# A change to a kernel

A Trainium2 kernel in Tile. Each change is traced through the code before it is run; then its result is given, and at the end why.

## The inputs

The reference program's inputs, by name, type and shape:

~~~text
L0_attn_x: float32 [1, 2048, 512]
L0_attn_Wq: float32 [2048, 512]
L0_attn_Wk: float32 [512, 512]
L0_attn_Wv: float32 [512, 512]
L0_attn_Wo: float32 [512, 2048]
L0_ffn_w_cls: float32 [64, 512]
L0_ffn_bias: float32 [64]
L0_ffn_w_gate_up: float32 [32, 512, 512]
L0_ffn_w_down: float32 [32, 256, 512]
~~~

## The kernel

This version passes the check below.

~~~python
from contextlib import ExitStack
import concourse.bass as bass
import concourse.tile as tile
from concourse import mybir
from concourse.bass import ts
from concourse.masks import make_identity
from concourse._compat import with_exitstack
F32 = mybir.dt.float32
I32 = mybir.dt.int32
BF16 = mybir.dt.bfloat16
AF = mybir.ActivationFunctionType
ALU = mybir.AluOpType
AX = mybir.AxisListType
PSUM = bass.MemoryType.PSUM
DRAM = bass.MemoryType.DRAM
P = 128
S = 2048
D = 512
H = 16
G = 4
R = H // G
HD = 128
SB = 512
NSB = S // SB
NC = SB // P
KD = D // P
E = 32
EZ = 64
TOPK = 8
CAP = 256
Q = 4
NQ = E // Q
SL = P // Q
C2 = SL + P
NCOL = 2 * E
FI = 256
NU = 10
AHEAD_W = 5
SCALE = 1.5
BIG = 16384.0
NONE = 4096
LISTED = S // P - 2
NS = (SL + P) * NCOL
XW = D + E
XR = S + P
@with_exitstack
def linattn_moe(
    ctx: ExitStack,
    tc: tile.TileContext,
    x: bass.AP,
    wqT: bass.AP,
    wkT: bass.AP,
    wvT: bass.AP,
    woT: bass.AP,
    wcT: bass.AP,
    bias: bass.AP,
    wgu: bass.AP,
    wdn: bass.AP,
    cosT: bass.AP,
    sinT: bass.AP,
    out: bass.AP,
):
    nc = tc.nc
    dram = ctx.enter_context(tc.tile_pool(name="dram", bufs=1, space=DRAM))
    const = ctx.enter_context(tc.tile_pool(name="const", bufs=1))
    rows = dram.tile([XR, XW], F32, name="rows")
    slots = [dram.tile([NS, 1], I32, name=f"slots{k}") for k in range(TOPK)]
    ident = const.tile([P, P], F32, name="ident")
    make_identity(nc, ident)
    causal = const.tile([P, P], F32, name="causal")
    nc.gpsimd.memset(causal, 1.0)
    nc.gpsimd.affine_select(
        out=causal, in_=causal, compare_op=ALU.is_ge, fill=0.0, base=0,
        pattern=[[1, P]], channel_multiplier=-1,
    )
    before = const.tile([P, P], F32, name="before")
    nc.gpsimd.memset(before, 1.0)
    nc.gpsimd.affine_select(
        out=before, in_=before, compare_op=ALU.is_gt, fill=0.0, base=0,
        pattern=[[1, P]], channel_multiplier=-1,
    )
    ones = const.tile([P, P], F32, name="ones")
    nc.gpsimd.memset(ones, 1.0)
    mhalf = const.tile([P, NC], F32, name="mhalf")
    nc.gpsimd.memset(mhalf, -0.5)
    off_e = const.tile([P, E], F32, name="off_e")
    nc.gpsimd.iota(off_e, pattern=[[-1, E]], base=int(BIG), channel_multiplier=0,
                   allow_small_or_imprecise_dtypes=True)
    places = const.tile([P, SL], F32, name="places")
    nc.gpsimd.iota(places, pattern=[[1, SL]], base=0, channel_multiplier=0,
                   allow_small_or_imprecise_dtypes=True)
    tok2 = const.tile([P, S // P, 2], BF16, name="tok2")
    nc.gpsimd.iota(tok2[:, :, 0], pattern=[[0, S // P]], base=0, channel_multiplier=1,
                   allow_small_or_imprecise_dtypes=True)
    nc.gpsimd.iota(tok2[:, :, 1], pattern=[[1, S // P]], base=-NONE // P, channel_multiplier=0,
                   allow_small_or_imprecise_dtypes=True)
    held = const.tile([P, NQ, 2], F32, name="held")
    nc.gpsimd.memset(held, 0.0)
    nobody_f = const.tile([P, NQ], F32, name="nobody_f")
    nc.gpsimd.iota(nobody_f, pattern=[[0, NQ]], base=S, channel_multiplier=1,
                   allow_small_or_imprecise_dtypes=True)
    ranks = const.tile([P, E], F32, name="ranks")
    nc.gpsimd.iota(ranks, pattern=[[1, NQ], [NQ, Q]], base=0, channel_multiplier=0,
                   allow_small_or_imprecise_dtypes=True)
    rank_b = const.tile([P, NQ], F32, name="rank_b")
    for j in range(Q):
        nc.gpsimd.iota(rank_b[ts(j, SL)], pattern=[[1, NQ]], base=NQ * j, channel_multiplier=0,
                       allow_small_or_imprecise_dtypes=True)
    number = const.tile([P, 1], F32, name="number")
    nc.gpsimd.iota(number, pattern=[[0, 1]], base=0, channel_multiplier=1,
                   allow_small_or_imprecise_dtypes=True)
    own = const.tile([2 * E, E], F32, name="own")
    nc.gpsimd.tensor_tensor(own, ident[: 2 * E, :E], ident[: 2 * E, E : 2 * E], ALU.add)
    placed = const.tile([2 * E, 2 * E], F32, name="placed")
    nc.gpsimd.memset(placed, 0.0)
    rank = const.tile([P, E], F32, name="rank")
    eids = const.tile([P, E], I32, name="eids")
    bits = const.tile([P, E // 2], F32, name="bits")
    nc.gpsimd.memset(bits[:, 0:1], 1.0)
    for i in (1, 2, 4, 8):
        nc.gpsimd.tensor_scalar(bits[:, i : 2 * i], bits[:, :i], float(2 ** i), None, ALU.mult)
    mine = const.tile([P, Q], F32, name="mine")
    nc.gpsimd.memset(mine, 0.0)
    for j in range(Q):
        nc.gpsimd.memset(mine[ts(j, SL), j : j + 1], 1.0)
    tok = const.tile([P, S // P], I32, name="tok")
    nc.gpsimd.iota(tok, pattern=[[P, S // P]], base=0, channel_multiplier=1)
    selcum = const.tile([P, E], F32, name="selcum")
    nc.gpsimd.memset(selcum, 0.0)
    bias_r = const.tile([P, EZ], F32, name="bias_r")
    wc = const.tile([P, KD, EZ], F32, name="wc")
    idx = const.tile([P, 2 * E], I32, name="idx")
    idx_m_f = const.tile([P, NQ], F32, name="idx_m_f")
    ai_last = const.tile([P, TOPK], I32, name="ai_last")
    flags = const.tile([P, 4], I32, name="flags")
    slots_v = [t.rearrange("(p j) o -> p (j o)", j=NCOL) for t in slots]
    units = ctx.enter_context(tc.tile_pool(name="units", bufs=NU))
    weights = {}
    more_units = []
    def load_pair(i):
        home = units if i % 5 < 3 else more_units[0]
        tag = "unit" if home is units else "more"
        vs = [nc.values_load(eids[0:1, n : n + 1], engines=[mybir.EngineType.SP], min_val=0, max_val=E - 1,
                             skip_runtime_bounds_check_because="places hold a permutation of the experts")
              for n in (2 * i, 2 * i + 1)]
        for n, v in zip((2 * i, 2 * i + 1), vs):
            gu = home.tile([P, KD, 2, FI // P, P], F32, tag=tag, name=f"gu_{n}")
            nc.sync.dma_start(out=gu.rearrange("p k a c f -> p k (a c f)"),
                              in_=wgu[bass.ds(v, 1)].rearrange("e (k p) f -> p (e k) f", p=P))
            weights[n] = gu
        dn = home.tile([P, 2, FI // P, D], F32, tag=tag, name=f"dn_{i}")
        for j, v in enumerate(vs):
            nc.sync.dma_start(out=dn[:, j], in_=wdn[bass.ds(v, 1)].rearrange("e (k p) f -> p (e k) f", p=P))
            weights[2 * i + j] = weights[2 * i + j], dn[:, j]
    def list_further(ch, ai):
        for k in range(TOPK):
            nc.gpsimd.indirect_dma_start(
                out=slots[k][:, :],
                out_offset=bass.IndirectOffsetOnAxis(ap=ai[:, k : k + 1], axis=0),
                in_=tok[:, ch : ch + 1],
                in_offset=None,
                bounds_check=NS - 1,
                oob_is_err=False,
            )
    with ExitStack() as ph:
        wts = ph.enter_context(tc.tile_pool(name="wts", bufs=1))
        blk = ph.enter_context(tc.tile_pool(name="blk", bufs=2))
        xnp = ph.enter_context(tc.tile_pool(name="xnp", bufs=1))
        qkp = ph.enter_context(tc.tile_pool(name="qkp", bufs=2))
        vap = ph.enter_context(tc.tile_pool(name="vap", bufs=NC))
        otp = ph.enter_context(tc.tile_pool(name="otp", bufs=G))
        stp = ph.enter_context(tc.tile_pool(name="stp", bufs=2))
        tmp = ph.enter_context(tc.tile_pool(name="tmp", bufs=2))
        sml = ph.enter_context(tc.tile_pool(name="sml", bufs=2))
        p_tr = ph.enter_context(tc.tile_pool(name="p_tr", bufs=2, space=PSUM))
        p_pj = ph.enter_context(tc.tile_pool(name="p_pj", bufs=2, space=PSUM))
        p_sc = ph.enter_context(tc.tile_pool(name="p_sc", bufs=1, space=PSUM))
        p_o = ph.enter_context(tc.tile_pool(name="p_o", bufs=2, space=PSUM))
        p_ms = ph.enter_context(tc.tile_pool(name="p_ms", bufs=1, space=PSUM))
        def load_block(sb):
            xs = blk.tile([P, NC, D], F32, tag="xs", name=f"xs_{sb}")
            if sb == 0:
                for c in range(NC):
                    nc.sync.dma_start(out=xs[:, c, :], in_=x[ts(c, P), :])
                first_weights()
            else:
                nc.sync.dma_start(out=xs, in_=x[ts(sb, SB), :].rearrange("(c p) d -> p c d", p=P))
            cs = blk.tile([P, SB], F32, tag="cs", name=f"cs_{sb}")
            nc.sync.dma_start(out=cs, in_=cosT[:, ts(sb, SB)])
            sn = blk.tile([P, SB], F32, tag="sn", name=f"sn_{sb}")
            nc.sync.dma_start(out=sn, in_=sinT[:, ts(sb, SB)])
            return xs, cs, sn
        wk = units.tile([P, KD, G * HD], F32, tag="unit", name="wk")
        wv = units.tile([P, KD, G * HD], F32, tag="unit", name="wv")
        wq = [units.tile([P, KD, R * HD], F32, tag="unit", name=f"wq_{g}") for g in range(G)]
        wo = [units.tile([P, R, D], F32, tag="unit", name=f"wo_{g}") for g in range(G)]
        def first_weights():
            nc.sync.dma_start(out=wk, in_=wkT.rearrange("(k p) o -> p k o", p=P))
            nc.sync.dma_start(out=wq[0], in_=wqT[:, ts(0, R * HD)].rearrange("(k p) o -> p k o", p=P))
        blocks = {0: load_block(0)}
        nc.sync.dma_start(out=wv, in_=wvT.rearrange("(k p) o -> p k o", p=P))
        for g in range(1, G):
            nc.sync.dma_start(out=wq[g], in_=wqT[:, ts(g, R * HD)].rearrange("(k p) o -> p k o", p=P))
        for g in range(G):
            nc.sync.dma_start(out=wo[g], in_=woT[ts(g, R * HD), :].rearrange("(h p) o -> p h o", p=P))
        nc.sync.dma_start(out=wc, in_=wcT.rearrange("(k p) o -> p k o", p=P))
        nc.sync.dma_start(out=bias_r, in_=bias.to_broadcast([P, EZ]))
        def rstd_of(var, n, name):
            v = sml.tile([P, n], F32, tag=f"lnv{n}", name=f"lnv_{name}")
            nc.vector.tensor_scalar(v, var, 1e-5, None, ALU.add)
            r = sml.tile([P, n], F32, tag=f"lnr{n}", name=f"lnr_{name}")
            rstd_of.last = nc.gpsimd.tensor_tensor(r, v, mhalf[:, :n], ALU.pow)
            return r
        def norm_block(sb):
            xs, _, _ = blocks[sb]
            mv = sml.tile([P, NC, 2], F32, tag="mv4", name=f"mv_{sb}")
            for c in range(NC):
                st = sml.tile([P, 6], F32, tag="st", name=f"st_{sb}_{c}")
                nc.vector.bn_stats(st, xs[:, c, :])
                nc.vector.bn_aggr(mv[:, c, :], st)
            rstd = rstd_of(mv[:, :, 1], NC, f"{sb}")
            xT = xnp.tile([P, KD, SB], F32, tag="xT", name=f"xT_{sb}")
            for c in range(NC):
                xn = tmp.tile([P, D], F32, tag="row", name=f"xn_{sb}_{c}")
                nc.vector.tensor_scalar(
                    xn, xs[:, c, :], mv[:, c, 0:1], rstd[:, c : c + 1], ALU.subtract, ALU.mult
                )
                pt = p_tr.tile([P, KD, P], F32, tag="tr", name=f"pxt_{sb}_{c}")
                for k in range(KD):
                    nc.tensor.transpose(pt[:, k, :], xn[:, ts(k, P)], ident)
                nc.scalar.copy(xT[:, :, ts(c, P)], pt)
            return xT
        def values(sb, c, xT):
            pv = p_pj.tile([P, G, HD], F32, tag="pj", name=f"pv_{sb}_{c}")
            pvf = pv.rearrange("p g d -> p (g d)")
            for k in range(KD):
                nc.tensor.matmul(pvf, lhsT=xT[:, k, ts(c, P)], rhs=wv[:, k, :],
                                 start=(k == 0), stop=(k == KD - 1))
            va = vap.tile([P, G, HD + 1], F32, tag="va", name=f"va_{sb}_{c}")
            nc.gpsimd.memset(va[:, :, HD : HD + 1], 1.0)
            nc.scalar.copy(va[:, :, :HD], pv)
            return va
        def rope_feature(dst, ps, sb, name):
            _, cs, sn = blocks[sb]
            b = tmp.tile([P, SB], F32, tag="rb", name=f"rb_{name}")
            hh = HD // 2
            nc.vector.tensor_tensor(dst, ps, cs, ALU.mult)
            nc.vector.tensor_tensor(b[:hh], ps[hh:], sn[hh:], ALU.mult)
            nc.vector.tensor_tensor(b[hh:], ps[:hh], sn[:hh], ALU.mult)
            nc.vector.tensor_tensor(dst, dst, b, ALU.add)
            nc.vector.tensor_scalar(b, dst, 0.0, None, ALU.min)
            nc.scalar.activation(b, b, AF.Exp)
            nc.vector.scalar_tensor_tensor(dst, dst, 0.0, b, ALU.max, ALU.add)
        def project(sb, g, xT):
            kT = qkp.tile([P, SB], F32, tag="kT", name=f"kT_{sb}_{g}")
            pk = p_pj.tile([P, SB], F32, tag="pj", name=f"pk_{sb}_{g}")
            for k in range(KD):
                nc.tensor.matmul(pk, lhsT=wk[:, k, ts(g, HD)], rhs=xT[:, k, :],
                                 start=(k == 0), stop=(k == KD - 1))
            rope_feature(kT, pk, sb, f"k{sb}_{g}")
            qT = qkp.tile([P, R, SB], F32, tag="qT", name=f"qT_{sb}_{g}")
            for r in range(R):
                pq = p_pj.tile([P, SB], F32, tag="pj", name=f"pq_{sb}_{g}_{r}")
                for k in range(KD):
                    nc.tensor.matmul(pq, lhsT=wq[g][:, k, ts(r, HD)], rhs=xT[:, k, :],
                                     start=(k == 0), stop=(k == KD - 1))
                rope_feature(qT[:, r, :], pq, sb, f"q{sb}_{g}_{r}")
            return kT, qT
        state = [None] * G
        def attend(sb, g, c, proj, va, oT):
            kT, qT = proj
            n = f"{sb}_{g}_{c}"
            cc = ts(c, P)
            psc = p_sc.tile([P, R, P], F32, tag="sc", name=f"psc_{n}")
            nc.tensor.matmul(psc, lhsT=kT[:, cc], rhs=qT[:, :, cc], start=True, stop=True)
            at = tmp.tile([P, R, P], F32, tag="at", name=f"at_{n}")
            nc.vector.tensor_tensor(at, psc, causal.unsqueeze(1).to_broadcast([P, R, P]), ALU.mult)
            old = state[g]
            osb = tmp.tile([P, R, HD], F32, tag="osb", name=f"osb_{n}")
            for j in range(R // 2):
                po = p_o.tile([P, 2, HD + 1], F32, tag="o", name=f"po_{n}_{j}")
                for i in range(2):
                    r = 2 * j + i
                    nc.tensor.matmul(po[:, i, :], lhsT=at[:, r, :], rhs=va[:, g, :],
                                     start=True, stop=(old is None))
                    if old is not None:
                        nc.tensor.matmul(po[:, i, :], lhsT=qT[:, r, cc], rhs=old,
                                         start=False, stop=True)
                den = sml.tile([P, 2], F32, tag="den", name=f"den_{n}_{j}")
                nc.vector.tensor_scalar(den, po[:, :, HD], 1e-6, None, ALU.add)
                nc.vector.reciprocal(den, den)
                for i in range(2):
                    nc.scalar.mul(osb[:, 2 * j + i, :], po[:, i, :HD], den[:, i : i + 1])
            if sb < NSB - 1 or c < NC - 1:
                pk = p_tr.tile([P, HD], F32, tag="tr", name=f"pk_{n}")
                nc.tensor.transpose(pk, kT[:, cc], ident)
                kk = tmp.tile([P, HD], F32, tag="kk", name=f"kk_{n}")
                nc.scalar.copy(kk, pk)
                pst = p_ms.tile([P, HD + 1], F32, tag="ms", name=f"pst_{n}")
                nc.tensor.matmul(pst, lhsT=kk, rhs=va[:, g, :], start=True, stop=True)
                new = stp.tile([P, HD + 1], F32, tag=f"st{g}", name=f"state_{n}")
                if old is None:
                    nc.vector.tensor_copy(new, pst)
                else:
                    nc.vector.tensor_tensor(new, pst, old, ALU.add)
                state[g] = new
            pt = p_tr.tile([P, R, P], F32, tag="tr", name=f"pot_{n}")
            for r in range(R):
                nc.tensor.transpose(pt[:, r, :], osb[:, r, :], ident)
            nc.vector.tensor_copy(oT[:, :, cc], pt)
        def output(sb, c, oTs, between=None):
            ch = sb * NC + c
            xs, _, _ = blocks[sb]
            px = p_pj.tile([P, D], F32, tag="pj", name=f"px_{ch}")
            for h in range(H):
                if between is not None and h == H // 2:
                    between()
                nc.tensor.matmul(px, lhsT=oTs[h // R][:, h % R, ts(c, P)], rhs=wo[h // R][:, h % R, :],
                                 start=(h == 0), stop=(h == H - 1))
            x1 = tmp.tile([P, D], F32, tag="row", name=f"x1_{ch}")
            nc.vector.tensor_tensor(x1, px, xs[:, c, :], ALU.add)
            tc.chain_iter_dep("out", nc.scalar.dma_start(out=out[ts(ch, P), :], in_=x1).ins)
            st = sml.tile([P, 6], F32, tag="st", name=f"st2_{ch}")
            nc.vector.bn_stats(st, x1)
            mv = sml.tile([P, 2], F32, tag="mv", name=f"mv2_{ch}")
            nc.vector.bn_aggr(mv, st)
            rstd = rstd_of(mv[:, 1:2], 1, f"2_{ch}")
            xw = tmp.tile([P, XW], F32, tag="xw", name=f"xw_{ch}")
            nc.vector.tensor_scalar(xw[:, :D], x1, mv[:, 0:1], rstd, ALU.subtract, ALU.mult)
            return xw
        def route(ch, xw):
            pt = p_tr.tile([P, KD, P], F32, tag="tr", name=f"prt_{ch}")
            for k in range(KD):
                nc.tensor.transpose(pt[:, k, :], xw[:, ts(k, P)], ident)
            xrT = tmp.tile([P, KD, P], F32, tag="osb", name=f"xrT_{ch}")
            nc.scalar.copy(xrT, pt)
            pl = p_ms.tile([P, EZ], F32, tag="ms", name=f"pl_{ch}")
            for k in range(KD):
                nc.tensor.matmul(pl, lhsT=xrT[:, k, :], rhs=wc[:, k, :],
                                 start=(k == 0), stop=(k == KD - 1))
            nmx = sml.tile([P, 1], F32, tag="nmx", name=f"nmx_{ch}")
            nc.vector.tensor_reduce(nmx, pl, AX.X, ALU.max, negate=True)
            sc = sml.tile([P, EZ], F32, tag="scr", name=f"scr_{ch}")
            nc.scalar.activation(sc, pl, AF.Exp, bias=nmx)
            sm = sml.tile([P, 1], F32, tag="sm", name=f"sm_{ch}")
            nc.vector.tensor_reduce(sm, sc, AX.X, ALU.add)
            nc.vector.reciprocal(sm, sm)
            nc.vector.tensor_scalar(sc, sc, sm, None, ALU.mult)
            sb_ = sml.tile([P, EZ], F32, tag="sbias", name=f"sbias_{ch}", bufs=1)
            nc.vector.tensor_tensor(sb_, sc, bias_r, ALU.add)
            t8 = sml.tile([P, TOPK], F32, tag="t8", name=f"t8_{ch}")
            nc.vector.max(out=t8, in_=sb_)
            rest = sml.tile([P, EZ], F32, tag="rest", name=f"rest_{ch}", bufs=1)
            nc.vector.match_replace(out=rest, in_to_replace=t8, in_values=sb_, imm_value=-3.0e38)
            sel = sml.tile([P, EZ], F32, tag="sel", name=f"sel_{ch}")
            nc.vector.tensor_tensor(sel, sb_, rest, ALU.not_equal)
            nc.vector.tensor_tensor(sc, sc, sel, ALU.mult)
            ws = sml.tile([P, 1], F32, tag="ws", name=f"ws_{ch}")
            nc.vector.tensor_reduce(ws, sc, AX.X, ALU.add)
            nc.vector.tensor_scalar(ws, ws, 1e-20, None, ALU.add)
            nc.vector.reciprocal(ws, ws)
            nc.vector.tensor_scalar(sc, sc, ws, SCALE, ALU.mult, ALU.mult)
            wz = sml.tile([P, 1], F32, tag="wz", name=f"wz_{ch}")
            nc.vector.tensor_reduce(wz, sc[:, E:], AX.X, ALU.add)
            nc.vector.tensor_scalar(wz, wz, 1.0, None, ALU.add)
            nc.vector.tensor_scalar(xw[:, D:], sc[:, :E], wz, None, ALU.mult)
            nc.scalar.dma_start(out=rows[ts(ch, P), :], in_=xw)
            pp = p_ms.tile([P, E], F32, tag="ms", name=f"pp_{ch}")
            nc.tensor.matmul(pp, lhsT=before, rhs=sel[:, :E], start=True, stop=False)
            nc.tensor.matmul(pp, lhsT=ones, rhs=selcum, start=False, stop=True)
            nc.vector.tensor_tensor(selcum, selcum, sel[:, :E], ALU.add)
            pos = sml.tile([P, E], F32, tag="pos", name=f"pos_{ch}")
            nc.vector.tensor_copy(pos, pp)
            if ch >= LISTED:
                free = sml.tile([P, E], F32, tag="hi", name=f"free_{ch}")
                nc.vector.tensor_scalar(free, sel[:, :E], -float(NONE), float(NONE), ALU.mult, ALU.add)
                nc.vector.tensor_tensor(free, pos, free, ALU.add)
                pf = p_ms.tile([E, P], F32, tag="ms", name=f"pf_{ch}")
                nc.tensor.transpose(pf, free, ident)
                fT = sml.tile([E, P], F32, tag="fT", name=f"fT_{ch}", bufs=1)
                nc.vector.tensor_copy(fT, pf)
                pn = p_ms.tile([P, E], F32, tag="ms", name=f"pn_{ch}")
                nc.tensor.matmul(pn, lhsT=fT, rhs=placed[:E, :E], start=True, stop=True)
                free = sml.tile([P, E], F32, tag="mi", name=f"at_place_{ch}")
                nc.vector.tensor_copy(free, pn)
                here = tmp.tile([P, E, SL], BF16, tag="rb", name=f"here_{ch}")
                ph_ = p_ms.tile([P, NQ, 2], F32, tag="ms", name=f"ph_{ch}")
                for i in range(2):
                    es = slice(i * E // 2, (i + 1) * E // 2)
                    nc.vector.tensor_tensor(here[:, es],
                                            free[:, es].unsqueeze(2).to_broadcast([P, E // 2, SL]),
                                            places.unsqueeze(1).to_broadcast([P, E // 2, SL]), ALU.is_equal)
                    for q in range(i * NQ // 2, (i + 1) * NQ // 2):
                        nc.tensor.matmul(ph_[:, q, :],
                                         lhsT=here[:, Q * q : Q * (q + 1), :].rearrange("p e s -> p (e s)"),
                                         rhs=tok2[:, ch, :], start=True, stop=True)
                nc.vector.tensor_tensor(held, held, ph_, ALU.add)
            hi = sml.tile([P, E], F32, tag="hi", name=f"hi_{ch}")
            nc.vector.tensor_scalar(hi, pos, float(C2), float(P * NCOL - E), ALU.is_ge, ALU.mult)
            ad = sml.tile([P, E], F32, tag="ad", name=f"ad_{ch}")
            nc.vector.scalar_tensor_tensor(ad, pos, -float(NCOL), off_e, ALU.mult, ALU.add)
            nc.vector.tensor_tensor(ad, ad, hi, ALU.add)
            ok = sml.tile([P, E], F32, tag="ok", name=f"ok_{ch}")
            nc.vector.scalar_tensor_tensor(ok, pos, float(CAP), sel[:, :E], ALU.is_lt, ALU.mult)
            nc.vector.tensor_tensor(ad, ad, ok, ALU.mult)
            a8 = sml.tile([P, TOPK], F32, tag="a8", name=f"a8_{ch}")
            nc.vector.max(out=a8, in_=ad)
            ai = ai_last
            if ch < S // P - 1:
                ai = sml.tile([P, TOPK], I32, tag="ai", name=f"ai_{ch}")
            nc.vector.tensor_scalar(ai, a8, -1.0, BIG, ALU.mult, ALU.add)
            return ch, ai
        def route_and_list(ch, xw):
            list_further(*route(ch, xw))
        def place():
            pc = p_ms.tile([P, E], F32, tag="ms", name="pc_so_far")
            nc.tensor.matmul(pc, lhsT=ones, rhs=selcum, start=True, stop=True)
            key = sml.tile([P, E], F32, tag="hi", name="key")
            nc.vector.scalar_tensor_tensor(key, pc, float(E), places, ALU.mult, ALU.subtract)
            mine_ = sml.tile([2 * E, E], F32, tag="mi", name="key_own")
            nc.vector.tensor_tensor(mine_, key[: 2 * E], own, ALU.mult)
            col = sml.tile([2 * E, 2], F32, tag="col", name="col", bufs=1)
            nc.vector.tensor_reduce(col[:, 0:1], mine_, AX.X, ALU.add)
            nc.vector.tensor_scalar(mine_, key[: 2 * E], col[:, 0:1], None, ALU.is_gt)
            nc.vector.tensor_reduce(col[:, 1:2], mine_, AX.X, ALU.add)
            for i in range(2):
                es = ts(i, E)
                nc.vector.tensor_scalar(placed[es, es], ranks[es], col[es, 1:2], None, ALU.is_equal)
            pr = p_ms.tile([P, 2, E], F32, tag="ms", name="p_rank")
            nc.tensor.matmul(pr[:, 0, :], lhsT=col[:E, 1:2].to_broadcast([E, P]), rhs=ident[:E, :E],
                             start=True, stop=True)
            nc.tensor.matmul(pr[:, 1, :], lhsT=number[:E].to_broadcast([E, P]), rhs=placed[:E, :E],
                             start=True, stop=True)
            nc.vector.tensor_copy(rank, pr[:, 0, :])
            nc.vector.tensor_copy(eids, pr[:, 1, :])
        def rows_so_far():
            idx_8b = tmp.tile([SL, TOPK, E], I32, tag="rb", name="idx_8b")
            for k in range(TOPK):
                nc.sync.dma_start(out=idx_8b[:, k, :], in_=slots_v[k][:SL, :E])
            low = sml.tile([SL, E], I32, tag="low", name="low", bufs=1)
            nc.vector.tensor_reduce(low, idx_8b.rearrange("s k e -> s e k"), AX.X, ALU.min)
            low_f = sml.tile([SL, E], F32, tag="hi", name="low_f")
            nc.vector.tensor_copy(low_f, low)
            pt = p_ms.tile([E, SL], F32, tag="ms", name="p_low")
            nc.tensor.transpose(pt, low_f, ident[:SL, :SL])
            lowT = sml.tile([E, Q, SL], F32, tag="fT", name="lowT", bufs=1)
            nc.vector.tensor_copy(lowT, pt.unsqueeze(1).to_broadcast([E, Q, SL]))
            pn = p_ms.tile([P, NQ, Q], F32, tag="ms", name="p_place")
            nc.tensor.matmul(pn, lhsT=lowT.rearrange("e j s -> e (j s)"), rhs=placed[:E, :E],
                             start=True, stop=True)
            part = sml.tile([P, NQ, Q], F32, tag="ad", name="part")
            nc.vector.tensor_tensor(part, pn, mine.unsqueeze(1).to_broadcast([P, NQ, Q]), ALU.mult)
            nc.vector.tensor_reduce(idx_m_f, part, AX.X, ALU.add)
        xTs = {0: norm_block(0)}
        nobody = tmp.tile([P, NCOL], I32, tag="kk", name="nobody")
        nc.gpsimd.iota(nobody, pattern=[[0, NCOL]], base=S, channel_multiplier=1)
        nothing = tmp.tile([SL, NCOL], I32, tag="kk", name="nothing")
        nc.gpsimd.iota(nothing, pattern=[[0, NCOL]], base=NONE, channel_multiplier=0)
        for t in slots_v:
            nc.gpsimd.dma_start(out=t[SL:], in_=nobody)
            nc.gpsimd.dma_start(out=t[:SL], in_=nothing)
        zeros = tmp.tile([P, XW], F32, tag="xw", name="zeros")
        nc.gpsimd.memset(zeros, 0.0)
        nc.gpsimd.dma_start(out=rows[S:XR, :], in_=zeros)
        projs = {(0, 0): project(0, 0, xTs[0])}
        oTs = {}
        waiting = []
        for sb in range(NSB):
            last = sb == NSB - 1
            if not last:
                blocks[sb + 1] = load_block(sb + 1)
            for g in range(G):
                if g == 0:
                    vas = [values(sb, c, xTs[sb]) for c in range(NC)]
                if g + 1 < G:
                    projs[sb, g + 1] = project(sb, g + 1, xTs[sb])
                elif not last:
                    xTs[sb + 1] = norm_block(sb + 1)
                    projs[sb + 1, 0] = project(sb + 1, 0, xTs[sb + 1])
                if last and g == 1:
                    place()
                if last and g == G - 1:
                    for i in range(2):
                        load_pair(i)
                oT = otp.tile([P, R, SB], F32, tag="oT", name=f"oT_{sb}_{g}")
                oTs[sb, g] = oT
                for c in range(NC):
                    attend(sb, g, c, projs[sb, g], vas[c], oT)
                    if g == G - 1:
                        if c != 1 and waiting:
                            route_and_list(*waiting.pop(0))
                        if c >= 1:
                            waiting.append((sb * NC + c - 1,
                                            output(sb, c - 1, [oTs[sb, i] for i in range(G)])))
            listed = []
            if last:
                rows_so_far()
            xw = output(sb, NC - 1, [oTs[sb, i] for i in range(G)],
                        (lambda: listed.append(route(*waiting.pop(0)))) if last else None)
            with tc.issue_after(rstd_of.last.ins):
                for one in listed:
                    list_further(*one)
            while waiting:
                route_and_list(*waiting.pop(0))
            if last:
                route(sb * NC + NC - 1, xw)
            else:
                waiting.append((sb * NC + NC - 1, xw))
        pc = p_ms.tile([E, 1], F32, tag="ms", name="pc")
        nc.tensor.matmul(pc, lhsT=selcum, rhs=ones[:, 0:1], start=True, stop=True)
        cnt = sml.tile([E, 1], F32, tag="cnt", name="cnt", bufs=1)
        nc.vector.tensor_copy(cnt, pc)
        pn = p_ms.tile([P, E], F32, tag="ms", name="pn")
        nc.tensor.matmul(pn, lhsT=cnt.to_broadcast([E, P]), rhs=placed[:E, :E], start=True, stop=True)
        big = sml.tile([P, 2, 2, E // 2], F32, tag="big", name="big")
        for i, n in enumerate((SL, C2)):
            nc.vector.tensor_scalar(big[:, i].rearrange("p a b -> p (a b)"), pn, float(n) + 0.5, None,
                                    ALU.is_ge)
        lanes = big[:, 0].rearrange("p a (b j) -> p (a b) j", j=Q)
        for j in range(Q - 2, -1, -1):
            nc.vector.tensor_tensor(lanes[:, :, j], lanes[:, :, j], lanes[:, :, j + 1], ALU.max)
        bigf = big.rearrange("p i a b -> p (i a) b")
        nc.vector.tensor_tensor(bigf, bigf, bits.unsqueeze(1).to_broadcast([P, 4, E // 2]), ALU.mult)
        bsum = sml.tile([P, 4], F32, tag="bsum", name="bsum")
        nc.vector.tensor_reduce(bsum, bigf, AX.X, ALU.add)
        nc.vector.tensor_copy(flags, bsum)
    more_units.append(ctx.enter_context(tc.tile_pool(name="more", bufs=6)))
    xgp = ctx.enter_context(tc.tile_pool(name="xgp", bufs=1))
    xep = ctx.enter_context(tc.tile_pool(name="xep", bufs=2))
    yp = ctx.enter_context(tc.tile_pool(name="yp", bufs=3))
    q_tr = ctx.enter_context(tc.tile_pool(name="q_tr", bufs=2, space=PSUM))
    q_gu = ctx.enter_context(tc.tile_pool(name="q_gu", bufs=2, space=PSUM))
    q_ta = ctx.enter_context(tc.tile_pool(name="q_ta", bufs=2, space=PSUM))
    q_y = ctx.enter_context(tc.tile_pool(name="q_y", bufs=2, space=PSUM))
    NF = FI // P
    M2 = CAP - C2
    EARLY = 3
    FIRST = 2
    idx8 = xgp.tile([P, TOPK, 2 * E], I32, name="idx8")
    idx_f = xgp.tile([P, NQ], F32, name="idx_f")
    idx_b = xgp.tile([P, NQ], I32, name="idx_b")
    idx_s = xgp.tile([P, NQ], I32, name="idx_s")
    same = xgp.tile([P, NQ, P], F32, name="same")
    _, words = nc.values_load_multi_w_load_instructions(
        flags[0:1, :], min_val=0, max_val=65535,
        skip_runtime_bounds_check_because="a sum of 16 different powers of two below 2^16",
    )
    def more(i, n):
        return (words[2 * i + n // 16] >> (n % 16)) & 1
    xg_b = [xgp.tile([P, XW], F32, name=f"xg_b{i}") for i in range(NQ)]
    xg_o = [xgp.tile([P, XW], F32, name=f"xg_o{i}") for i in range(2)]
    xg_t = [xgp.tile([P, XW], F32, name=f"xg_t{i}") for i in range(2)]
    xg_1 = [xgp.tile([P, XW], F32, name=f"xg_1{i}") for i in range(2)]
    xg_2 = xgp.tile([P, XW], F32, name="xg_2")
    xg_r = xgp.tile([P, XW], F32, name="xg_r")
    for t in xg_o + xg_t + xg_1 + [xg_2, xg_r]:
        nc.scalar.mul(t, ident[:, 0:1].to_broadcast([P, XW]), 0.0)
    nc.vector.scalar_tensor_tensor(idx_f, held[:, :, 1], float(P), held[:, :, 0], ALU.mult, ALU.add)
    nc.vector.scalar_tensor_tensor(idx_f, idx_f, float(NONE), idx_m_f, ALU.add, ALU.min)
    nc.vector.tensor_tensor(idx_f, idx_f, nobody_f, ALU.min)
    nc.vector.tensor_copy(idx_b, idx_f)
    def find_same():
        dup = xep.tile([P, NQ], F32, tag="dup", name="dup")
        for i in range(NQ // Q):
            pr = q_tr.tile([P, Q, P], F32, tag="tr", name=f"pr_{i}")
            for j in range(Q):
                q = i * Q + j
                nc.tensor.matmul(pr[:, j, :], lhsT=idx_f[:, q : q + 1].to_broadcast([P, P]), rhs=ident,
                                 start=True, stop=True)
            qs = slice(i * Q, (i + 1) * Q)
            nc.vector.tensor_tensor(same[:, qs, :], pr, idx_f[:, qs].unsqueeze(2).to_broadcast([P, Q, P]),
                                    ALU.is_equal)
            later = yp.tile([P, Q, P], F32, tag="z", name=f"later_{i}", bufs=2)
            nc.vector.tensor_tensor(later, same[:, qs, :], before.unsqueeze(1).to_broadcast([P, Q, P]),
                                    ALU.mult)
            nc.vector.tensor_reduce(dup[:, qs], later, AX.X, ALU.max)
        row = xep.tile([P, NQ], F32, tag="row", name="row")
        nc.vector.tensor_tensor(row, nobody_f, idx_f, ALU.subtract)
        nc.vector.tensor_tensor(row, row, dup, ALU.mult)
        nc.vector.tensor_tensor(row, row, idx_f, ALU.add)
        nc.vector.tensor_copy(idx_s, row)
    def column(n, i):
        return idx[:, i * E + n : i * E + n + 1]
    def gather(t, i, n):
        return nc.gpsimd.indirect_dma_start(
            out=t,
            out_offset=None,
            in_=rows[:, :],
            in_offset=bass.IndirectOffsetOnAxis(ap=i, axis=0),
            bounds_check=n - 1,
            oob_is_err=False,
        )
    def weight(xg, k, what, of, name):
        one = xep.tile([P, E], F32, tag="one", name=f"one_{name}")
        nc.vector.scalar_tensor_tensor(one[:k], what, of, xg[:k, D:], ALU.is_equal, ALU.mult)
        w = xep.tile([P, 1], F32, tag="w", name=f"w_{name}", bufs=4)
        nc.vector.tensor_reduce(w[:k], one[:k], AX.X, ALU.add)
        return w
    def scatter(y, i):
        one = nc.gpsimd.indirect_dma_start(
            out=out,
            out_offset=bass.IndirectOffsetOnAxis(ap=i, axis=0),
            in_=y,
            in_offset=None,
            bounds_check=S - 1,
            oob_is_err=False,
            compute_op=ALU.add,
        )
        tc.chain_iter_dep("out", one.ins)
    def transposed(n, xg, xeT, m):
        pt = q_tr.tile([P, KD, P], F32, tag="tr", name=f"pe_{n}")
        for k in range(KD):
            nc.tensor.transpose(pt[:, k, :], xg[:, ts(k, P)], ident)
        nc.vector.tensor_copy(xeT, pt[:, :, :m])
    def group_up(q):
        xg = xg_b[q]
        xeT = xep.tile([P, KD, P], F32, tag="xeT_b", name=f"xeT_b{q}")
        transposed(f"b{q}", xg, xeT, P)
        w = weight(xg, P, rank, rank_b[:, q : q + 1], f"b{q}")
        acts = []
        for c in range(NF):
            pu = q_gu.tile([P, 2, P], F32, tag="gu", name=f"pu_b{q}_{c}")
            for k in range(KD):
                for j in range(Q):
                    nc.tensor.matmul(pu[ts(j, SL)], lhsT=xeT[:, k, ts(j, SL)],
                                     rhs=weights[Q * q + j][0][:, k, :, c, :],
                                     start=(k == 0), stop=(k == KD - 1))
            act = xep.tile([P, P], F32, tag=f"act_b{c}", name=f"act_b{q}_{c}")
            nc.scalar.activation(act, pu[:, 0, :], AF.Silu)
            nc.vector.scalar_tensor_tensor(act, act, w, pu[:, 1, :], ALU.mult, ALU.mult)
            acts.append(act)
        return acts
    def group_down(q, acts):
        py = q_y.tile([P, D], F32, tag="y", name=f"py_b{q}")
        for c, act in enumerate(acts):
            pa = q_ta.tile([P, P], F32, tag="ta", name=f"pa_{q}_{c}")
            nc.tensor.transpose(pa, act, ident)
            aT = xep.tile([P, P], F32, tag="aT_b", name=f"aT_b{q}_{c}")
            nc.scalar.copy(aT, pa)
            for j in range(Q):
                nc.tensor.matmul(py[ts(j, SL), :], lhsT=aT[:, ts(j, SL)], rhs=weights[Q * q + j][1][:, c, :],
                                 start=(c == 0), stop=(c == NF - 1))
        y = yp.tile([P, D], F32, tag="y_b", name=f"y_b{q}", bufs=2)
        nc.vector.tensor_copy(y, py)
        ps = q_y.tile([P, D], F32, tag="y", name=f"ps_{q}")
        nc.tensor.matmul(ps, lhsT=same[:, q, :], rhs=y, start=True, stop=True)
        z = yp.tile([P, D], F32, tag="z", name=f"z_{q}", bufs=2)
        nc.scalar.copy(z, ps)
        scatter(z, idx_s[:, q : q + 1])
    def over(e, parts):
        n = f"{e}_{len(parts)}"
        of = float(e // Q + NQ * (e % Q))
        m = sum(k for _, k in parts)
        xeT = xep.tile([P, KD, P + M2], F32, tag="xeT", name=f"xeT_{n}")
        at = 0
        for i, (xg, k) in enumerate(parts):
            transposed(f"{n}_{i}", xg, xeT[:, :, at : at + k], k)
            at += k
        ws = [weight(xg, k, rank[:k], of, f"{n}_{i}") for i, (xg, k) in enumerate(parts)]
        aTs = []
        for c in range(NF):
            pu = q_gu.tile([P, 2, P + M2], F32, tag="gu", name=f"pu_{n}_{c}")
            for a in range(2):
                for k in range(KD):
                    nc.tensor.matmul(pu[:, a, :m], lhsT=weights[e][0][:, k, a, c, :], rhs=xeT[:, k, :m],
                                     start=(k == 0), stop=(k == KD - 1))
            aT = xep.tile([P, P + M2], F32, tag=f"aT{c}", name=f"aT_{n}_{c}")
            nc.scalar.activation(aT[:, :m], pu[:, 0, :m], AF.Silu)
            nc.vector.tensor_tensor(aT[:, :m], aT[:, :m], pu[:, 1, :m], ALU.mult)
            aTs.append(aT)
        at = 0
        pys = []
        for i, (xg, k) in enumerate(parts):
            pys.append(q_y.tile([P, D], F32, tag="y", name=f"py_{n}_{i}"))
        for c in range(NF):
            at = 0
            for py, (xg, k) in zip(pys, parts):
                nc.tensor.matmul(py[:k, :], lhsT=aTs[c][:, at : at + k], rhs=weights[e][1][:, c, :],
                                 start=(c == 0), stop=(c == NF - 1))
                at += k
        for i, (py, (xg, k)) in enumerate(zip(pys, parts)):
            y = yp.tile([P, D], F32, tag="y", name=f"y_{n}_{i}")
            if i:
                nc.vector.tensor_scalar(y[:k], py[:k], ws[i][:k], None, ALU.mult)
            else:
                nc.scalar.mul(y[:k], py[:k], ws[i][:k])
            scatter(y[:k], column(e, i)[:k])
    for i in range(2, AHEAD_W):
        load_pair(i)
    for q in range(EARLY):
        g = gather(xg_b[q], idx_b[:, q : q + 1], XR)
    with tc.issue_after(g.ins):
        list_further(S // P - 1, ai_last)
        for q in range(EARLY, NQ):
            gather(xg_b[q], idx_b[:, q : q + 1], XR)
    ahead = group_up(0)
    find_same()
    for q in range(FIRST):
        group_down(q, ahead)
        ahead = group_up(q + 1) if q + 1 < FIRST else None
    for k in range(TOPK):
        nc.scalar.dma_start(out=idx8[:, k, :], in_=slots_v[k][SL:])
    idx_e = xep.tile([P, 2 * E], I32, tag="idx_e", name="idx_e", bufs=1)
    nc.vector.tensor_reduce(idx_e, idx8.rearrange("p k c -> p c k"), AX.X, ALU.min)
    idx_ef = xep.tile([P, 2 * E], F32, tag="idx_ef", name="idx_ef", bufs=1)
    nc.vector.tensor_copy(idx_ef, idx_e)
    pi = q_ta.tile([2 * E, P], F32, tag="ta", name="p_idx")
    nc.tensor.transpose(pi, idx_ef, ident)
    idx_eT = xep.tile([2 * E, P], F32, tag="idx_eT", name="idx_eT", bufs=1)
    nc.vector.tensor_copy(idx_eT, pi)
    pi = q_ta.tile([P, 2 * E], F32, tag="ta", name="p_idx_n")
    nc.tensor.matmul(pi, lhsT=idx_eT, rhs=placed, start=True, stop=True)
    nc.vector.tensor_copy(idx, pi)
    def gather_first(q):
        gather(xg_o[q % 2], column(Q * q, 0), S)
        gather(xg_t[q % 2], column(Q * q, 1), S)
    def lane(q, j):
        n = Q * q + j
        with tc.If(more(0, n)):
            one = xg_1[q % 2] if j == 1 else xg_2
            if j > 1:
                gather(one, column(n, 0), S)
            gather(xg_r, column(n, 1), S)
            with tc.If(more(1, n)) as cond:
                over(n, [(one, P), (xg_r, M2)])
            with cond.Else():
                over(n, [(one, P)])
            if j + 1 < Q:
                lane(q, j + 1)
    gather_first(0)
    for q in range(NQ):
        if q < NQ - 1:
            now = [q] if q < NQ - 2 else [q, q + 1]
            for i in now:
                if i + 1 < NQ:
                    gather_first(i + 1)
                gather(xg_1[i % 2], column(Q * i + 1, 0), S)
                over(Q * i, [(xg_o[i % 2], P), (xg_t[i % 2], M2)])
            if q == NQ - 2:
                for i in now:
                    lane(i, 1)
        if ahead:
            group_down(q, ahead)
            ahead = None
        if FIRST <= q + 1 < NQ:
            ahead = group_up(q + 1)
        if q < NQ - 2:
            lane(q, 1)
        for i in range(2 * q, 2 * q + 2):
            if i + AHEAD_W < E // 2:
                load_pair(i + AHEAD_W)
def _rope_tables():
    import numpy as np
    inv = np.float32(1.0) / np.power(
        np.float32(10000.0), np.arange(0, HD, 2, dtype=np.float32) / np.float32(HD)
    )
    freqs = np.outer(inv.astype(np.float32), np.arange(S, dtype=np.float32))
    cos, sin = np.cos(freqs), np.sin(freqs)
    return (
        np.ascontiguousarray(np.concatenate([cos, cos], 0), dtype=np.float32),
        np.ascontiguousarray(np.concatenate([sin, -sin], 0), dtype=np.float32),
    )
def kernel(**inputs):
    import numpy as np
    import concourse.bacc as bacc
    from concourse.bass_utils import run_bass_kernel_spmd
    given = {name: np.asarray(a) for name, a in inputs.items()}
    cosT, sinT = _rope_tables()
    arrays = {
        "x": given["L0_attn_x"].reshape(S, D),
        "wqT": given["L0_attn_Wq"].T,
        "wkT": given["L0_attn_Wk"].T,
        "wvT": given["L0_attn_Wv"].T,
        "woT": given["L0_attn_Wo"].T,
        "wcT": given["L0_ffn_w_cls"].T,
        "bias": given["L0_ffn_bias"].reshape(1, EZ),
        "wgu": given["L0_ffn_w_gate_up"],
        "wdn": given["L0_ffn_w_down"],
        "cosT": cosT,
        "sinT": sinT,
    }
    arrays = {f"in_{name}_dram": np.ascontiguousarray(a) for name, a in arrays.items()}
    nc = bacc.Bacc("TRN2", target_bir_lowering=False, num_devices=1)
    args = [
        nc.dram_tensor(name, a.shape, mybir.dt.from_np(a.dtype), kind="ExternalInput").ap()
        for name, a in arrays.items()
    ]
    args.append(nc.dram_tensor("out_0_dram", (S, D), F32, kind="ExternalOutput").ap())
    with tile.TileContext(nc) as tc:
        linattn_moe(tc, *args)
    r = run_bass_kernel_spmd(nc, [arrays], core_ids=[0])
    return r.results[0]["out_0_dram"].reshape(1, S, D)
~~~

## The check

Each version is built for the chip and then run in the instruction-level simulator with its race detector on. The run must end, and the outputs must be finite and agree with the reference within bounds. A version can fail by a data race, a semaphore race, a deadlock, NaN or inf, wrong values, a read of memory that it has not written, or a refusal by the build. The simulator fills memory that was never written with NaN and refuses most reads of bytes that still belong to an earlier tile. Tile gives a tile its slot at its first write; tiles of one tag take their slots in the order in which the code first writes them, while other ready work may be reordered; a deadlock over slots is found when the kernel is built.

## Change 1, to the kernel above

~~~diff
--- before.py
+++ after.py
@@ -42,7 +42,18 @@
 LISTED = S // P - 2
 NS = (SL + P) * NCOL
 XW = D + E
+LATE = NQ - 2
 XR = S + P
+def place_of(r):
+    if r < NQ:
+        return r, 0
+    r -= NQ
+    n = NQ - LATE
+    if r < n * (Q - 1):
+        return LATE + r % n, 1 + r // n
+    r -= n * (Q - 1)
+    return r % LATE, 1 + r // LATE
+RANK = {place_of(r): r for r in range(E)}
 @with_exitstack
 def linattn_moe(
     ctx: ExitStack,
@@ -99,13 +110,17 @@
     nobody_f = const.tile([P, NQ], F32, name="nobody_f")
     nc.gpsimd.iota(nobody_f, pattern=[[0, NQ]], base=S, channel_multiplier=1,
                    allow_small_or_imprecise_dtypes=True)
-    ranks = const.tile([P, E], F32, name="ranks")
-    nc.gpsimd.iota(ranks, pattern=[[1, NQ], [NQ, Q]], base=0, channel_multiplier=0,
-                   allow_small_or_imprecise_dtypes=True)
+    ranks = const.tile([P, NQ, Q], F32, name="ranks")
     rank_b = const.tile([P, NQ], F32, name="rank_b")
     for j in range(Q):
-        nc.gpsimd.iota(rank_b[ts(j, SL)], pattern=[[1, NQ]], base=NQ * j, channel_multiplier=0,
-                       allow_small_or_imprecise_dtypes=True)
+        for qs in (slice(0, LATE), slice(LATE, NQ)):
+            step = RANK[qs.start + 1, j] - RANK[qs.start, j]
+            pattern = [[step, qs.stop - qs.start]]
+            nc.gpsimd.iota(ranks[:, qs, j], pattern=pattern, base=RANK[qs.start, j], channel_multiplier=0,
+                           allow_small_or_imprecise_dtypes=True)
+            nc.gpsimd.iota(rank_b[ts(j, SL), qs], pattern=pattern, base=RANK[qs.start, j],
+                           channel_multiplier=0, allow_small_or_imprecise_dtypes=True)
+    ranks = ranks.rearrange("p q j -> p (q j)")
     number = const.tile([P, 1], F32, name="number")
     nc.gpsimd.iota(number, pattern=[[0, 1]], base=0, channel_multiplier=1,
                    allow_small_or_imprecise_dtypes=True)
@@ -433,6 +448,7 @@
                              start=True, stop=True)
             nc.vector.tensor_copy(rank, pr[:, 0, :])
             nc.vector.tensor_copy(eids, pr[:, 1, :])
+            return col[:E, 1:2]
         def rows_so_far():
             idx_8b = tmp.tile([SL, TOPK, E], I32, tag="rb", name="idx_8b")
             for k in range(TOPK):
@@ -478,7 +494,7 @@
                     xTs[sb + 1] = norm_block(sb + 1)
                     projs[sb + 1, 0] = project(sb + 1, 0, xTs[sb + 1])
                 if last and g == 1:
-                    place()
+                    rank_e = place()
                 if last and g == G - 1:
                     for i in range(2):
                         load_pair(i)
@@ -508,17 +524,17 @@
                 waiting.append((sb * NC + NC - 1, xw))
         pc = p_ms.tile([E, 1], F32, tag="ms", name="pc")
         nc.tensor.matmul(pc, lhsT=selcum, rhs=ones[:, 0:1], start=True, stop=True)
-        cnt = sml.tile([E, 1], F32, tag="cnt", name="cnt", bufs=1)
-        nc.vector.tensor_copy(cnt, pc)
-        pn = p_ms.tile([P, E], F32, tag="ms", name="pn")
-        nc.tensor.matmul(pn, lhsT=cnt.to_broadcast([E, P]), rhs=placed[:E, :E], start=True, stop=True)
+        more_than = sml.tile([E, 2], F32, tag="more_than", name="more_than", bufs=1)
+        for i, n in enumerate((SL, C2)):
+            nc.vector.tensor_scalar(more_than[:, i : i + 1], pc, float(n) + 0.5, None, ALU.is_ge)
+        pn = p_ms.tile([P, 2, E], F32, tag="ms", name="pn")
+        for i, (op, tag) in enumerate(((ALU.is_le, "hi"), (ALU.is_equal, "mi"))):
+            of = sml.tile([E, E], F32, tag=tag, name=f"of_{i}")
+            nc.vector.tensor_scalar(of, places[:E], rank_e, None, op)
+            nc.tensor.matmul(pn[:, i, :], lhsT=more_than[:, i : i + 1].to_broadcast([E, P]), rhs=of,
+                             start=True, stop=True)
         big = sml.tile([P, 2, 2, E // 2], F32, tag="big", name="big")
-        for i, n in enumerate((SL, C2)):
-            nc.vector.tensor_scalar(big[:, i].rearrange("p a b -> p (a b)"), pn, float(n) + 0.5, None,
-                                    ALU.is_ge)
-        lanes = big[:, 0].rearrange("p a (b j) -> p (a b) j", j=Q)
-        for j in range(Q - 2, -1, -1):
-            nc.vector.tensor_tensor(lanes[:, :, j], lanes[:, :, j], lanes[:, :, j + 1], ALU.max)
+        nc.vector.tensor_scalar(big.rearrange("p i a b -> p i (a b)"), pn, 0.5, None, ALU.is_ge)
         bigf = big.rearrange("p i a b -> p (i a) b")
         nc.vector.tensor_tensor(bigf, bigf, bits.unsqueeze(1).to_broadcast([P, 4, E // 2]), ALU.mult)
         bsum = sml.tile([P, 4], F32, tag="bsum", name="bsum")
@@ -545,15 +561,14 @@
         flags[0:1, :], min_val=0, max_val=65535,
         skip_runtime_bounds_check_because="a sum of 16 different powers of two below 2^16",
     )
-    def more(i, n):
-        return (words[2 * i + n // 16] >> (n % 16)) & 1
+    def more(i, r):
+        return (words[2 * i + r // 16] >> (r % 16)) & 1
     xg_b = [xgp.tile([P, XW], F32, name=f"xg_b{i}") for i in range(NQ)]
     xg_o = [xgp.tile([P, XW], F32, name=f"xg_o{i}") for i in range(2)]
     xg_t = [xgp.tile([P, XW], F32, name=f"xg_t{i}") for i in range(2)]
-    xg_1 = [xgp.tile([P, XW], F32, name=f"xg_1{i}") for i in range(2)]
-    xg_2 = xgp.tile([P, XW], F32, name="xg_2")
+    xg_n = [xgp.tile([P, XW], F32, name=f"xg_n{i}") for i in range(3)]
     xg_r = xgp.tile([P, XW], F32, name="xg_r")
-    for t in xg_o + xg_t + xg_1 + [xg_2, xg_r]:
+    for t in xg_o + xg_t + xg_n + [xg_r]:
         nc.scalar.mul(t, ident[:, 0:1].to_broadcast([P, XW]), 0.0)
     nc.vector.scalar_tensor_tensor(idx_f, held[:, :, 1], float(P), held[:, :, 0], ALU.mult, ALU.add)
     nc.vector.scalar_tensor_tensor(idx_f, idx_f, float(NONE), idx_m_f, ALU.add, ALU.min)
@@ -649,7 +664,7 @@
         scatter(z, idx_s[:, q : q + 1])
     def over(e, parts):
         n = f"{e}_{len(parts)}"
-        of = float(e // Q + NQ * (e % Q))
+        of = float(RANK[e // Q, e % Q])
         m = sum(k for _, k in parts)
         xeT = xep.tile([P, KD, P + M2], F32, tag="xeT", name=f"xeT_{n}")
         at = 0
@@ -714,41 +729,51 @@
     def gather_first(q):
         gather(xg_o[q % 2], column(Q * q, 0), S)
         gather(xg_t[q % 2], column(Q * q, 1), S)
-    def lane(q, j):
-        n = Q * q + j
-        with tc.If(more(0, n)):
-            one = xg_1[q % 2] if j == 1 else xg_2
-            if j > 1:
-                gather(one, column(n, 0), S)
-            gather(xg_r, column(n, 1), S)
-            with tc.If(more(1, n)) as cond:
-                over(n, [(one, P), (xg_r, M2)])
+    def number_of(r):
+        q, j = place_of(r)
+        return Q * q + j
+    def gather_rank(r):
+        gather(xg_n[r % 3], column(number_of(r), 0), S)
+    def reload(n, r):
+        v = nc.values_load(eids[0:1, n : n + 1], engines=[mybir.EngineType.SP], min_val=0, max_val=E - 1,
+                           skip_runtime_bounds_check_because="places hold a permutation of the experts")
+        gu, dn = again[r % 2]
+        nc.sync.dma_start(out=gu.rearrange("p k a c f -> p k (a c f)"),
+                          in_=wgu[bass.ds(v, 1)].rearrange("e (k p) f -> p (e k) f", p=P))
+        nc.sync.dma_start(out=dn[:, 0], in_=wdn[bass.ds(v, 1)].rearrange("e (k p) f -> p (e k) f", p=P))
+        weights[n] = gu, dn[:, 0]
+    def further(r):
+        n = number_of(r)
+        with tc.If(more(0, r)):
+            if n // Q < LATE:
+                reload(n, r)
+            with tc.If(more(1, r)) as cond:
+                gather(xg_r, column(n, 1), S)
+                over(n, [(xg_n[r % 3], P), (xg_r, M2)])
             with cond.Else():
-                over(n, [(one, P)])
-            if j + 1 < Q:
-                lane(q, j + 1)
+                over(n, [(xg_n[r % 3], P)])
+            if r + 3 < E:
+                gather_rank(r + 3)
+            if r + 1 < E:
+                further(r + 1)
     gather_first(0)
     for q in range(NQ):
-        if q < NQ - 1:
-            now = [q] if q < NQ - 2 else [q, q + 1]
-            for i in now:
-                if i + 1 < NQ:
-                    gather_first(i + 1)
-                gather(xg_1[i % 2], column(Q * i + 1, 0), S)
-                over(Q * i, [(xg_o[i % 2], P), (xg_t[i % 2], M2)])
-            if q == NQ - 2:
-                for i in now:
-                    lane(i, 1)
+        if q + 1 < NQ:
+            gather_first(q + 1)
+        over(Q * q, [(xg_o[q % 2], P), (xg_t[q % 2], M2)])
         if ahead:
             group_down(q, ahead)
             ahead = None
         if FIRST <= q + 1 < NQ:
             ahead = group_up(q + 1)
-        if q < NQ - 2:
-            lane(q, 1)
         for i in range(2 * q, 2 * q + 2):
             if i + AHEAD_W < E // 2:
                 load_pair(i + AHEAD_W)
+    for r in range(NQ, NQ + 3):
+        gather_rank(r)
+    again = [(units.tile([P, KD, 2, FI // P, P], F32, tag="unit", name=f"gu_again{i}"),
+              units.tile([P, 2, FI // P, D], F32, tag="unit", name=f"dn_again{i}")) for i in range(2)]
+    further(NQ)
 def _rope_tables():
     import numpy as np
     inv = np.float32(1.0) / np.power(
~~~

### Trace

1. The hunks in order.
 - Constants: `LATE = 6`, `place_of` and `RANK` replace the formula `q + NQ*j`.
 - `ranks` becomes [P, 8, 4], filled by strided iotas and then flattened. `rank_b` is filled in two column ranges.
 - `place()` returns `col[:E, 1:2]`, kept as `rank_e`.
 - The tail of the first phase replaces `cnt` by `more_than` [32, 2], gives `pn` the shape [P, 2, 32], and adds two `of` tiles under tags "hi" and "mi". The `lanes` maximum goes.
 - `more(i, r)` is indexed by rank.
 - `xg_1` (2) and `xg_2` (1) become `xg_n` (3).
 - `over` takes `of` from `RANK`.
 - `lane` goes. `number_of`, `gather_rank`, `reload` and `further` come, and the main loop is straight, followed by one nest from rank 8 on.
 - Four tiles named `again` are requested from `units`, tag "unit".

2. Is `place_of` a bijection? r = 0..7 gives (r, 0). With n = 2, r = 8..13 gives (6,1), (7,1), (6,2), (7,2), (6,3), (7,3). r = 14..31 gives (0..5, 1), (0..5, 2), (0..5, 3). That is 8 + 6 + 18 = 32 distinct places, so `RANK` has every key.

3. Do the iotas match? For j = 0, base 0 step 1 over six columns, then base 6 step 1. For j = 1: base 14, then base 8. For j = 2: 20, then 10. For j = 3: 26, then 12. Each step is `RANK[1,j] - RANK[0,j]` = 1 or `RANK[7,j] - RANK[6,j]` = 1. All 32 columns of `ranks` and all four 32-partition parts of `rank_b` are written. The outputs are GpSimd writes to SBUF, starting at partitions 0, 32, 64 and 96. The flattened order is 4q + j, which is the place number. `placed[es, es], ranks[es]` still compares [32, 32].

4. Do the consumers of places agree? `placed[e, n]` is 1 when ranks[n] equals the rank of e. `eids`, `idx` and the lists all go through `placed`. `group_up` uses `rank_b`, and `over` uses `RANK[e // Q, e % Q]` with e the place. For r = 14 the place is n = 1 and `of` = 14, so the weight of the right expert is picked from `rank`. The mapping is consistent.

5. The flags. `col[:, 1]` counts keys above the expert's own, so rank 0 is the busiest at the time of `place()`. `more_than[e, 0]` is count ≥ 32.5 and `more_than[e, 1]` is count ≥ 160.5. `of_0[e, r]` is r ≤ rank_e and `of_1` is r = rank_e; `places` is 0..31 in each row. `pn[:, 0, r]` therefore counts crowded experts of rank r or more, and `pn[:, 1, r]` concerns rank r alone. Can late tokens break the order? A low-ranked expert that overfills later sets every flag from 0 to its rank, so the nest reaches it. `big` flattened is i*32 + r, the 16 bits are per (i, r // 16), and `words[2 * i + r // 16] >> (r % 16)` reads just that.

6. Memory of that tail. `col` has tag "col", `bufs=1`, and no other tile takes the tag; the later read only extends its life, inside `ph`. `pc` is read twice by VectorE before `pn` is first written, with `p_ms` having one slot: the second `more_than` write precedes the first matmul in code, so there is no circular wait. Do the two `start=True` matmuls into one bank harm each other? Each group is one matmul on its own 32 columns; the Trainium skill's PSUM page says the flag clears bits and not data, and nothing accumulates afterwards. Operands: K = 32 on both sides, M = 128, N = 32, all SBUF starting at partition 0. VectorE takes one PSUM input, `pn`, with an fp32 immediate. "hi" and "mi" have two slots each and their earlier holders are done with by their readers. `big` is fully written by one [P, 2, 32] instruction.

7. Space. `xgp` holds the same number of [P, XW] tiles; `ranks` is the same size; `more_than` replaces `cnt`. `again` adds no slots, since tag "unit" keeps ten.

8. Slots of "unit". Pairs with i % 5 < 3 go there, three tiles each: 0, 1, 2, 5, 6, 7, 10, 11, 12, 15. After q = 0, pairs 5 and 6 take six of seven slots: the one spare slot and those of pairs 0 and 1, whose readers (`over(0)`, group 0) are done. Middle: after q = 3, pairs 11 and 12 take six of seven slots: the spare one and those of pairs 6 and 7. Last: after q = 5, pair 15 takes three of seven slots: the spare one and those of pairs 10 and 11. Live afterwards are pairs 12 and 15 (places 24, 25, 30, 31), six tiles, needed by `further(8..13)`. Four slots remain for `gu_again0/1` and `dn_again0/1`: exactly ten.
 The pool "more" has six: pairs 3, 4, then 8, 9, then 13, 14. Pair 8 is loaded after q = 1, and pair 3 is done with before the main loop; pairs 13 and 14 after q = 4, which ends 8 and 9. Removing `lane` only ends earlier weights sooner.

9. Could the If be entered while pair 10 or 11 still has unscheduled readers, so that a first write inside waits for ever? The scatters inside the nest go through `tc.chain_iter_dep("out", one.ins)`, behind those of `over(20)` and `group_down(5)`, which depend on all of those weights' matmuls. The earlier readers are thus ahead of the unit.

10. Are weights still present where `further` uses them? r = 8 is place 25, 9 is 29, 10 is 26, 11 is 30, 12 is 27, 13 is 31: all in pairs 12 to 15, never overwritten before. For r ≥ 14, `n // Q < LATE` holds each time (q = 0..5), and `reload` refreshes `weights[n]` before `over`. r = 14 writes `again[0]`, r = 15 `again[1]`, r = 16 `again[0]` again, after the matmuls of r = 14, a WAR that Tile tracks on the tile. `dn[:, 1]` of `again` is never written; is it read? `weights[n] = gu, dn[:, 0]` and `over` reads `[1][:, c, :]` only, so no.

11. The gathers. `gather_rank(8..10)` fills `xg_n[2]`, `xg_n[0]`, `xg_n[1]`. At r = 8 `over` reads `xg_n[2]`, then `gather_rank(11)` refills `xg_n[2]`. At r = 28 rank 31 is fetched; r = 29 fetches nothing. Each rank's rows are requested within an If that encloses its use. Skipped indices leave earlier finite rows, since all of `xg_n` and `xg_r` are zeroed by `nc.scalar.mul`, and the scatter drops indices from S on. `xg_r` is gathered only in the branch that reads it.

12. The If structure: `cond.Else()` follows its If directly, and the recursion is outside both. Twenty-four levels need conditions from `words` only; each `reload` adds one SP value, used at once. HWDGE loads within an If are new, as are tiles first written in one If and last read deeper. Nothing printed shows a limit there. `eids` is written in `place()` and stays in `const`.

13. The main loop: `gather_first(q + 1)` writes the other parity, whose last reader was `over(Q*(q-1))`. `ahead` is built at q = 1..6 and used at 2..7. At q = 7 place 28 is in pair 14, loaded after q = 4, and pair 15 was loaded after q = 5.

14. Weighing: no fault was found. The riskiest new access is the first write of `gu_again0` inside the nest at r = 14; the unit count of step 8 (6 + 4 = 10), with the "out" chain of step 9, closes it. What remains is unseen behaviour of deep Ifs with loads inside. The forecast is a pass.

Verdict before the run: it passes the check (chance of passing: 80 in 100).

### Result

The version passed the check. It also gave the right result on a Trainium2 chip.

## Why change 1 passed

A near version deadlocked:

~~~text
DeadlockException: Deadlock detected!
Tile gu_again_1_8460 (needed by I-7676, BassTileConditionalBlock from kernel.py::748) is waiting for a slot of tag 'unit' of pool 'units' (bufs=10); only 5 of that tag's slots are held (by dn_12_6954, dn_15_7281, gu_25_6952, gu_30_7277, gu_31_7279), but this control-flow block can't start until as many are free as its body uses.
If the tiles on a line above must be live at the same time, raise bufs= for their tag or give some of them another tag.
  line 813, in kernel: with tile.TileContext(nc) as tc:
~~~

From that version to this one:

~~~diff
--- before.py
+++ after.py
@@ -735,11 +735,10 @@
     def gather_rank(r):
         gather(xg_n[r % 3], column(number_of(r), 0), S)
-    def reload(n):
+    def reload(n, r):
         v = nc.values_load(eids[0:1, n : n + 1], engines=[mybir.EngineType.SP], min_val=0, max_val=E - 1,
                            skip_runtime_bounds_check_because="places hold a permutation of the experts")
-        gu = units.tile([P, KD, 2, FI // P, P], F32, tag="unit", name=f"gu_again_{n}")
+        gu, dn = again[r % 2]
         nc.sync.dma_start(out=gu.rearrange("p k a c f -> p k (a c f)"),
                           in_=wgu[bass.ds(v, 1)].rearrange("e (k p) f -> p (e k) f", p=P))
-        dn = units.tile([P, 2, FI // P, D], F32, tag="unit", name=f"dn_again_{n}")
         nc.sync.dma_start(out=dn[:, 0], in_=wdn[bass.ds(v, 1)].rearrange("e (k p) f -> p (e k) f", p=P))
         weights[n] = gu, dn[:, 0]
@@ -748,5 +747,5 @@
         with tc.If(more(0, r)):
             if n // Q < LATE:
-                reload(n)
+                reload(n, r)
             with tc.If(more(1, r)) as cond:
                 gather(xg_r, column(n, 1), S)
@@ -773,4 +772,6 @@
     for r in range(NQ, NQ + 3):
         gather_rank(r)
+    again = [(units.tile([P, KD, 2, FI // P, P], F32, tag="unit", name=f"gu_again{i}"),
+              units.tile([P, 2, FI // P, D], F32, tag="unit", name=f"dn_again{i}")) for i in range(2)]
     further(NQ)
 def _rope_tables():
~~~

The easiest place to break was slot space for the second loads of weights inside the nest that begins at `further(NQ)`. The message gives the rule: a control-flow block "can't start until as many are free as its body uses". All 24 levels sit in the block opened at rank 8.

The near version made two new "unit" tiles in each `reload`. Ranks 14 to 31 reload, so the body used 18 × 2 = 36 new tiles of a pool with ten slots. Its message names five slots as held (`dn_12`, `dn_15`, `gu_25`, `gu_30`, `gu_31`), which leaves five. The first reload, at rank 14, is place 1, whose tile is the `gu_again_1` named as waiting.

In the version that passed, `again = [...]` requests four tiles once and `gu, dn = again[r % 2]` reuses them. The body then uses four slots and 5 + 4 = 9 fit in ten. The five held ones are what ranks 8, 11 and 13 (places 25, 30, 31) still read. `gu_24` was last read by `over(24)` in the main loop. Reuse is safe for the data: rank 16 overwrites `again[0]` after rank 14 has read it, and Tile tracks that dependency.

The trace in hindsight. Steps 8 and 9 decided it: they found the slot demand of the nest and bounded it by the four `again` tiles. They did not state the message's condition on when the block can start.

Step 8 is false in "six tiles" and "exactly ten": `gu_24` is no longer held, so five are, and the total is nine. Step 14 repeats it in "6 + 4 = 10".

Step 11 is false in "Each rank's rows are requested within an If": ranks 8, 9 and 10 are gathered before `further(NQ)`, outside any If.

Step 12 left open a limit on deep Ifs with loads inside; the pass shows that these 24 levels build and that the kernel runs with them, though not how many of them the inputs entered.

To carry over. When tile requests move into a Tile conditional block and other tiles of their tag, which its body does not use, stay live across it, count every new tile of that tag that the whole body requests, nested levels included, against the slots free at entry. Tiles requested once and reused inside count once.
